# A change to a kernel

A Trainium2 kernel in raw Bass. Each change is traced through the code before it is run; then its result is given, and at the end why.

## The inputs

From the reference program:

~~~python
kernel_name = 'mk_hybrid_d2_jaxref_r4_1bf1d2'
~~~

The reference program's inputs, by name, type and shape:

~~~text
L0_attn_a_x: float32 [8, 512, 256]
L0_attn_a_Wq: float32 [256, 256]
L0_attn_a_Wk: float32 [256, 256]
L0_attn_a_Wv: float32 [256, 256]
L0_attn_a_Wproj: float32 [256, 256]
L0_attn_a_lq1: float32 [16]
L0_attn_a_lk1: float32 [16]
L0_attn_a_lq2: float32 [16]
L0_attn_a_lk2: float32 [16]
L0_attn_b_gamma_h: float32 [256]
L0_attn_b_wq_h: float32 [256, 512]
L0_attn_b_wkv_h: float32 [256, 1024]
L0_attn_b_wo_h: float32 [512, 256]
L0_attn_b_ln_g: float32 [256]
L0_attn_b_ln_b: float32 [256]
L0_attn_b_wqkv_l: float32 [256, 1536]
L0_attn_b_wo_l: float32 [512, 256]
L0_attn_b_rt_q: float32 [256]
L0_attn_b_rt_kv: float32 [256]
L0_ffn_router_w: float32 [256, 8]
L0_ffn_router_b: float32 [8]
L0_ffn_sw1: float32 [256, 512]
L0_ffn_sb1: float32 [512]
L0_ffn_sw2: float32 [512, 256]
L0_ffn_sb2: float32 [256]
L0_ffn_rw1: float32 [8, 256, 512]
L0_ffn_rb1: float32 [8, 512]
L0_ffn_rw2: float32 [8, 512, 256]
L0_ffn_rb2: float32 [8, 256]
L1_attn_a_W_in: float32 [1024, 256]
L1_attn_a_conv_w: float32 [512, 1, 4]
L1_attn_a_conv_b: float32 [512]
L1_attn_a_W_x: float32 [32, 512]
L1_attn_a_W_dt: float32 [16, 512]
L1_attn_a_b_dt: float32 [16]
L1_attn_a_A_log: float32 [16]
L1_attn_a_D: float32 [512]
L1_attn_a_W_out: float32 [256, 512]
L1_attn_b_Wq: float32 [256, 256]
L1_attn_b_bq: float32 [256]
L1_attn_b_Wk: float32 [256, 256]
L1_attn_b_bk: float32 [256]
L1_attn_b_Wv: float32 [256, 256]
L1_attn_b_bv: float32 [256]
L1_attn_b_Wo: float32 [256, 256]
L1_attn_b_bo: float32 [256]
L1_ffn_w_gate: float32 [704, 256]
L1_ffn_w_up: float32 [704, 256]
L1_ffn_w_down: float32 [256, 704]
~~~

## The kernel

This version passes the check below. Parts that the changes do not touch are left out, as marked.

~~~python
import math
from contextlib import ExitStack
import numpy as np
import concourse.bass as bass
from concourse import mybir
F32 = mybir.dt.float32
F32R = mybir.dt.float32r
BF16 = mybir.dt.bfloat16
U32 = mybir.dt.uint32
ALU = mybir.AluOpType
ACT = mybir.ActivationFunctionType
AX = mybir.AxisListType
P = 128
B, T, C = 8, 512, 256
NT = T // P
# ... lines 16 to 18 left out
def bcast(ap, axis, n):
    a = ap.unsqueeze(axis)
    shape = list(a.shape)
    shape[axis] = n
    return a.to_broadcast(shape)
# ... lines 24 to 35 left out
class Core:
    def __init__(self, nc, ctx):
        self.nc = nc
        self.res = ctx.enter_context(nc.sbuf_tensor("residual", [P, B, NT, C], F32))
        self.mv = ctx.enter_context(nc.sbuf_tensor("mean_var", [P, B, NT, 2], F32))
        self.rstd = ctx.enter_context(nc.sbuf_tensor("rstd", [P, B, NT], F32))
        self.std = ctx.enter_context(nc.sbuf_tensor("std", [P, B, NT], F32))
        self.mv1 = ctx.enter_context(nc.sbuf_tensor("mean_var_1", [P, NT, 2], F32))
        self.stats = ctx.enter_context(nc.sbuf_tensor("bn_stats", [P, NT, 6], F32))
# ... lines 45 to 60 left out
def std_of_tokens(core, act, std_ready):
    core.nc.scalar.activation(core.std[:, :, :], core.mv[:, :, :, 1], ACT.Sqrt, bias=core.eps[:, :],
                              scale=1.0).then_inc(std_ready, 1)
# ... lines 64 to 69 left out
        last = core.nc.vector.tensor_scalar(core.xn[:, t, :], core.res[:, b, t, :], core.mv[:, b, t, 0:1],
                                            core.rstd[:, b, t:t + 1], ALU.subtract, ALU.mult)
# ... lines 72 to 79 left out
DA_D = C // DA_H // 2
# ... lines 81 to 89 left out
def diff_attention(core, w, a, spill, beside, s_x, load_rows, load_tables):
# ... lines 91 to 107 left out
    pool_table = [(-29, "xhi", 0), (-26, "square", 0), (-25, "square", 1), (-24, "square", 2), (-23, "square", 3),
# ... lines 109 to 124 left out
    with own, ctx:
        def sb(name, shape, dt=F32):
            return ctx.enter_context(nc.sbuf_tensor("da_" + name, shape, dt))
# ... lines 128 to 148 left out
        s_mv, s_std, s_lam, s_ready, s_w, s_whi = (sem(x) for x in ("mv", "std", "lam", "ready", "w", "whi"))
# ... lines 150 to 161 left out
        def filled(eng, job):
            eng.wait_ge(s_odd, place[job] + 1)
        with nc.Block() as block:
            @block.sync
            def _(sp):
# ... lines 167 to 169 left out
                for b in range(B):
                    for i in range(CHUNKS):
# ... lines 172 to 175 left out
                        for par in range(2):
                            for slot, src in enumerate((hi, lo, hi) if i % 2 == 0 else (hi, hi, lo)):
                                rows = spill[i, par, DA_D * slot:DA_D * slot + DA_D]
# ... lines 179 to 274 left out
            def _(act):
                def exponentials(hv, u):
# ... lines 277 to 279 left out
                    for sub in range(2):
# ... lines 281 to 283 left out
                        nc.scalar.activation(pt[:, n % RING, c0:c1], ps[:, S_BANK + 2 * (unit % 2) + sub, 0:c1 - c0],
                                             ACT.Exp, scale=1.0 / math.sqrt(DA_D)).then_inc(s_e, 1)
# ... lines 286 to 325 left out
                def root(kind, b):
                    if kind == "row":
                        act.wait_ge(s_mv, b + 1)
                        nc.scalar.activation(core.std[:, b, :], core.mv[:, b, :, 1], ACT.Sqrt, bias=core.eps[:, :],
                                             scale=1.0).then_inc(s_std, 1)
                    elif kind == "rms":
                        act.wait_ge(s_sum, NT * (b + 1))
                        nc.scalar.activation(ssum[:, :, :], ssum[:, :, :], ACT.Sqrt, bias=core.rms_eps[:, :],
                                             scale=1.0 / DA_D).then_inc(s_rms, 1)
                    else:
                        act.wait_ge(s_var, b + 1)
                        nc.scalar.activation(var[:, :], var[:, :], ACT.Sqrt, bias=core.eps[:, :],
                                             scale=1.0 / 32).then_inc(s_std2, 1)
                act.wait_ge(s_lam, 1)
                nc.scalar.activation(lams[:, 2:4], lams[:, 0:2], ACT.Exp).then_inc(s_lam, 1)
# ... lines 341 to 356 left out
            def _(dve):
                def groups(x):
                    return x.rearrange("p (c d r) -> p c d r", d=DA_D, r=4)
                def empty(job):
# ... lines 361 to 382 left out
                    if kind == "out":
                        filled(dve, job)
                        nc.vector.tensor_tensor(core.res[:, b, 2 * i:2 * i + 2, :], bank.rearrange("p (t c) -> p t c", t=2),
                                                core.res[:, b, 2 * i:2 * i + 2, :], ALU.add).then_inc(free, 1)
# ... lines 387 to 415 left out
                def scaled(b, t):
                    nc.vector.tensor_tensor(groups(qk[:, t, :]), groups(qk[:, t, :]),
                                            bcast(srcp[:, t, :].rearrange("p (c r) -> p c r", r=4), 2, DA_D), ALU.mult).then_inc(s_qn, 1)
                def rope(b, t):
# ... lines 420 to 424 left out
                    nc.vector.tensor_tensor(qk[:, t, :], qk[:, t, :], rot[:, t % 2, :], ALU.add).then_inc(s_rope, 1)
# ... lines 426 to 441 left out
                def rescale(b, i):
                    dve.wait_ge(s_std2, b + 1)
                    nc.vector.reciprocal(mean[:, :], var[:, :])
# ... lines 445 to 447 left out
                    nc.vector.tensor_tensor(heads_of(b), heads_of(b), bcast(mean[:, :], 2, 32), ALU.mult).then_inc(s_ln, 1)
                jobs_of = {"stats": row_stats, "normal": normal, "xlo": low_x, "sum": sum_squares, "rms": rms, "scaled": scaled, "rope": rope,
                           "mean": mean_of, "centre": centre, "square": square, "var": variance, "scale": rescale}
# ... lines 451 to 474 left out
            def _(pool):
                def triangle(n):
# ... lines 477 to 479 left out
                    nc.gpsimd.tensor_tensor(three, three, bcast(w["da_tri"][:, :], 1, 3), ALU.mult).then_inc(s_tri, 1)
# ... lines 481 to 492 left out
                def swap(b, t):
# ... lines 494 to 499 left out
                    nc.gpsimd.tensor_tensor(rot[:, t % 2, :].rearrange("p (c a e) -> p c a e", a=2, e=32),
                                            halves[:, :, ::-1, :], bcast(w["da_sin"][:, t, :, :], 1, 8),
# ... lines 502 to 517 left out
NE, TOPK = 8, 2
# ... lines 519 to 522 left out
UNIT = T
UNITS = (TOPK * B * T + NE * (UNIT - 1)) // UNIT
SPARE = NE * REGION
SPARES = UNITS - TOPK * B * T // UNIT
ROWS = SPARE + SPARES * UNIT
class Choice:
    def __init__(self, core, w, space, tag):
        self.core, self.ys = core, w["moe_ys"]
        self.place = space.enter_context(core.nc.sbuf_tensor(f"{tag}_place", [P, B, NT, TOPK], U32))
        self.tw = space.enter_context(core.nc.sbuf_tensor(f"{tag}_tw", [P, B, NT, TOPK], F32))
    def gather(self, b, t, k, rows, done):
# ... lines 534 to 543 stand in the diff
    nc, ps = core.nc, core.ps
    XT_BANK, UP_BANK, ROUTE_BANK, Y_BANK = 0, 2, 5, 6
    items = [("shared" if b < shared_first else "route", b) for b in range(B)]
    items += [("pause", 0), ("pause", 1)] + [("unit", u) for u in range(UNITS)]
    items += [("shared", b) for b in range(shared_first, B)]
    N = len(items)
    RING = 5
    load_of, loads, number, turned = {}, [], {}, {}
    for i, (kind, n) in enumerate(items):
# ... lines 553 to 565 left out
    with own, ctx:
        def sb(name, shape, dt=F32):
            return ctx.enter_context(nc.sbuf_tensor(f"{tag}_" + name, shape, dt))
# ... lines 569 to 575 left out
        idf = sb("idf", [P, NT, TOPK])
        tw, place = choice.tw, choice.place
        oh = [sb(f"oh{k}", [P, NT, NE]) for k in range(TOPK)]
        chosen, before = sb("chosen", [P, NT, NE]), sb("before", [P, NT + 1, NE])
        b2 = sb("b2", [P, 2, C])
        placef = sb("placef", [P, NT, TOPK])
        rank, spot = sb("rank", [P, NT, NE]), sb("spot", [P, TOPK, NT, NE])
# ... lines 583 to 595 left out
        s_std, s_norm, s_xn, s_xT, s_xraw, s_xhi, s_xlo = (sem(n) for n in ("std", "norm", "xn", "xT", "xraw", "xhi", "xlo"))
# ... lines 597 to 604 left out
        per_batch = 16 * NT * TOPK
# ... lines 606 to 611 left out
        def free_slot(eng, i):
            j = i - RING
            if j >= 0:
                if j in turned:
                    eng.wait_ge(s_xT, turned[j] + 1)
                if j in routed:
                    b = routed[j]
                    eng.wait_ge(s_scatter[b % 2], per_batch * (b // 2 + 1))
        def rows_of(t, row):
            return t[bass.ds(row, UNIT), :].rearrange("(t p) c -> p t c", p=P)
        with nc.Block() as block:
# ... lines 623 to 677 left out
            def _(pe):
# ... lines 679 to 702 left out
                def ranks(b):
                    pe.wait_ge(s_wt, b + 1)
                    pe.wait_ge(s_xraw, min(b + 2, B))
                    here = ps[:, XT_BANK, 0:NT * NE]
# ... lines 707 to 755 left out
            def _(act):
                def normalise_rows(i):
                    b, k = items[i][1], normal_no[i]
                    free_slot(act, i)
                    for t in range(NT):
                        last = nc.scalar.activation(xr[slot(i)][:, t, :], core.res[:, b, t, :], ACT.Identity,
                                                    bias=shift[:, b, t:t + 1], scale=core.rstd[:, b, t:t + 1])
# ... lines 763 to 771 left out
                def exponentials(b):
                    act.wait_ge(s_lgs, b + 1)
                    nc.scalar.activation(lg[:, :, :], lg[:, :, :], ACT.Exp).then_inc(s_exp, 1)
                def hidden(i):
                    for m in range(HCH):
# ... lines 777 to 780 left out
                        nc.scalar.activation(h_raw[:, m % 2, :], ps[:, UP_BANK + n % 3, :], ACT.Gelu,
                                             bias=b1[:, load_of[i] % 2, m:m + 1]).then_inc(s_g, 1)
# ... lines 783 to 808 left out
            def _(dve):
# ... lines 810 to 908 left out
                def take(i):
# ... lines 910 to 918 left out
                    for half in range(2):
# ... lines 920 to 922 left out
                        if kind == "unit":
                            nc.vector.tensor_tensor(y[:, pair_of, :], bank, bcast(b2[:, load_of[i] % 2, :], 1, 2),
                                                    ALU.add).then_inc(s_sum, 1)
                        else:
                            nc.vector.tensor_tensor(core.res[:, n, pair_of, :], bank, core.res[:, n, pair_of, :],
                                                    ALU.add).then_inc(s_sum, 1)
# ... lines 929 to 984 left out
LB_H, LB_D, LB_W = 8, 64, 64
# ... lines 986 to 1002 left out
def routed_attention(core, w, a, choice, rounded):
# ... lines 1004 to 1033 left out
    with own, ctx:
        def sb(name, shape, dt=F32):
            return ctx.enter_context(nc.sbuf_tensor("lb_" + name, shape, dt))
# ... lines 1037 to 1046 left out
        fetched = [[x[:, t, :] for t in range(NT)] for x in (xl, hn)]
# ... lines 1048 to 1063 left out
        s_fetch, s_added, s_stats, s_root, s_scales, s_ready, s_ml, s_whi, s_wlo, s_wh = (
            sem(n) for n in ("fetch", "added", "stats", "root", "scales", "ready", "ml", "whi", "wlo", "wh"))
# ... lines 1066 to 1080 left out
        def filled(eng, job):
            eng.wait_ge(s_odd, place[job] + 1)
        with nc.Block() as block:
# ... lines 1084 to 1251 left out
            def _(act):
                def split_weights(i):
                    act.wait_ge(s_wl[i], 16)
                    nc.scalar.activation(wqkv[0][:, :, i * LB_I:(i + 1) * LB_I], raw_w[i], ACT.Copy,
                                         scale=(LB_D ** -0.5 if i == 0 else 1.0)).then_inc(s_whi, 1)
# ... lines 1257 to 1264 left out
                def empty(job):
# ... lines 1266 to 1286 left out
                    if kind == "x":
                        if b:
                            act.wait_ge(s_xlo, b)
                        nc.scalar.activation(raw[:, i, :], bank, ACT.Identity, bias=w["lb_lnb"][:, i:i + 1],
                                             scale=w["lb_lng"][:, i:i + 1]).then_inc(s_raw, 1)
# ... lines 1292 to 1346 left out
                def root(b):
                    act.wait_ge(s_stats, b + 1)
                    nc.scalar.activation(core.std[:, b, :], core.mv[:, b, :, 1], ACT.Sqrt, bias=core.eps[:, :], scale=1.0)
                    nc.scalar.activation(tmp[:, 0, :], tmp[:, 2, :], ACT.Sqrt, bias=core.eps[:, :], scale=1.0)
                    nc.scalar.activation(tmp[:, 1, :], tmp[:, 2, :], ACT.Sqrt, scale=float(C)).then_inc(s_root, 1)
# ... lines 1352 to 1365 left out
            def _(dve):
# ... lines 1367 to 1376 left out
                def reciprocals(n):
                    dve.wait_ge(s_e, n + 1)
                    nc.vector.reciprocal(rr[:, n % RING, :], sums[:, n % RING, :]).then_inc(s_r, 1)
# ... lines 1380 to 1385 left out
                def empty(job):
# ... lines 1387 to 1393 left out
                        dve.drain().then_inc(free, 1)
                    if kind == "y":
                        filled(dve, job)
                        nc.vector.tensor_tensor(core.res[:, b, 2 * i:2 * i + 2, :], bank.rearrange("p (t c) -> p t c", t=2),
                                                core.res[:, b, 2 * i:2 * i + 2, :], ALU.add).then_inc(free, 1)
                        if i == 1:
                            dve.drain()
                            token_stats(core, dve, b)
                def add(b, k):
# ... lines 1403 to 1409 stand in the diff
                    dve.drain()
                    nc.vector.tensor_scalar(tmp[:, 2, :], core.mv[:, b, :, 1], LN_EPS, None, ALU.add)
                    dve.drain()
                    nc.vector.reciprocal(tmp[:, 2, :], tmp[:, 2, :])
                    dve.drain()
                    nc.vector.tensor_tensor(tmp[:, 2, :], tmp[:, 2, :], core.mv[:, b, :, 1], ALU.mult).then_inc(s_stats, 1)
                def scales(b):
                    dve.wait_ge(s_root, b + 1)
                    nc.vector.reciprocal(core.rstd[:, b, :], core.std[:, b, :])
                    nc.vector.tensor_scalar(tmp[:, 1, :], tmp[:, 1, :], 1e-12, None, ALU.max)
                    dve.drain()
                    nc.vector.reciprocal(tmp[:, 0:2, :], tmp[:, 0:2, :])
                    dve.drain()
                    nc.vector.tensor_tensor(s1[:, b, :], core.rstd[:, b, :], tmp[:, 0, :], ALU.mult)
                    nc.vector.scalar_tensor_tensor(s2[:, b, :], core.rstd[:, b, :], float(C) ** 0.5, tmp[:, 1, :],
                                                   ALU.mult, ALU.mult).then_inc(s_scales, 1)
                    dve.drain()
                def dots(b):
                    if b >= 2:
                        filled(dve, ("row", b - 2, 1))
                    for r in range(2):
                        for t in range(NT):
                            nc.vector.scalar_tensor_tensor(junk[:, 0:C], core.res[:, b, t, :], core.mv[:, b, t, 0:1],
# ... lines 1433 to 1435 left out
                    nc.vector.tensor_tensor(scol[:, b % 2, :, :], scol[:, b % 2, :, :], bcast(core.rstd[:, b, :], 1, 2),
# ... lines 1437 to 1464 left out
                jobs_of = {"round": round_weights, "add": add, "stats": lambda b, i: stats(b), "scales": lambda b, i: scales(b),
# ... lines 1466 to 1468 left out
                for x in xT:
                    for c0 in (0, LB_W + T):
                        nc.vector.tensor_copy(x[:, :, c0:c0 + LB_W], bcast(junk[:, 0:LB_W], 1, 2))
# ... lines 1472 to 1496 left out
            def _(pool):
                def scale(n):
                    pool.wait_ge(s_r, n + 1)
                    nc.gpsimd.tensor_tensor(pq[:, n % RING, :, :], pq[:, n % RING, :, :],
                                            bcast(rr[:, n % RING, :], 2, 2 * P), ALU.mult).then_inc(s_p, 1)
                def fetch(b, n):
                    if n == 0 and b:
                        pool.wait_ge(s_added, 2 * b)
                        filled(pool, ("x", b - 1, 1))
                        pool.wait_ge(s_hn, b)
                    choice.gather(b, n // TOPK, n % TOPK, fetched, s_fetch)
                def normal_rows(b):
# ... lines 1509 to 1511 left out
                    for t in range(NT):
                        last = nc.gpsimd.tensor_scalar(xl[:, t, :], core.res[:, b, t, :], core.mv[:, b, t, 0:1],
                                                       s1[:, b, t:t + 1], ALU.subtract, ALU.mult)
                    last.then_inc(s_xl, 1)
                def heavy_rows(b):
                    for t in range(NT):
                        nc.gpsimd.tensor_scalar(hn[:, t, :], core.res[:, b, t, :], core.mv[:, b, t, 0:1],
# ... lines 1519 to 1551 left out
                jobs_of = {"fetch": fetch, "xl": lambda b, i: normal_rows(b), "hn": lambda b, i: heavy_rows(b),
# ... lines 1553 to 1557 left out
                for s in range(first_slot, last_slot):
                    if 0 <= s + 1 < NS:
                        scale(s + 1)
                    for kind, b, i in pool_jobs.get(s, ()):
                        jobs_of[kind](b, i)
MB_E, MB_N, MB_TAPS = 2 * C, 16, 4
MB_EC = MB_E // P
MB_LV = 7
def state_space(core, w, choice):
    nc, ps = core.nc, core.ps
    SLOTS = 3 * NT
    NODD, PAIR_BANK, STATE_BANK, Y_BANK = 3, 3, 5, 6
    HALO = MB_TAPS - 1
    table = [(-14, "x", 0), (-14, "x", 1), (-13, "xi", 0), (-13, "xi", 1), (-12, "xi", 2), (-12, "xi", 3),
             (-11, "z", 0), (-11, "z", 1), (-10, "z", 2), (-10, "z", 3), (-8, "dbc", 0), (-8, "ut", 0), (-7, "dt", 0),
             (-7, "ut", 1), (-6, "wb", 0), (-6, "ut", 2), (-5, "wc", 0), (-5, "ut", 3), (-2, "cd", 0), (-2, "bst", 0)]
    table += [(3 * i + 4, "turn", i) for i in range(NT)] + [(10, "out", 0), (15, "out", 1)]
    vector_table = [(-17, "add", 0), (-15, "scale", 0), (-12, "conv", 0), (-11, "conv", 1), (-11, "conv", 2), (-10, "conv", 3),
                    (-6, "delta", 0), (-5, "scan", 0), (-4, "state", 0), (-4, "cdp", 0), (-3, "parts", 0), (1, "parts", 1)]
    pool_table = [(-18, "fetch", 0)]
    scalar_table = [(-16, "root", 0), (-15, "normal", 0), (-11, "u", 0), (-11, "u", 1), (-10, "u", 2), (-9, "u", 3), (-6, "decay", 0), (-3, "parts", 0), (1, "parts", 1)]
    def spread(jobs):
        slots = {}
        for b in range(B):
            for at, kind, i in jobs:
                slots.setdefault(SLOTS * b + at, []).append((kind, b, i))
        return slots
    odd, vector_jobs, scalar_jobs, pool_jobs = (spread(x) for x in (table, vector_table, scalar_table, pool_table))
    order = [job for at in sorted(odd) for job in odd[at]]
    place = {job: n for n, job in enumerate(order)}
    first_slot, last_slot = min(pool_jobs), max(odd) + 1
    ctx = ExitStack()
    own = Semaphores(nc)
    with own, ctx:
        def sb(name, shape, dt=F32):
            return ctx.enter_context(nc.sbuf_tensor("mb_" + name, shape, dt))
        def sem(name):
            return own.named("mb_" + name)
        xi, uT, yT = sb("xi", [P, MB_EC, HALO + T]), sb("uT", [P, MB_EC, T]), sb("yT", [P, MB_EC, T])
# ... lines 1597 to 1604 left out
        fetched = [[xi[:, 2 * k + t // 2, HALO + t % 2 * C:HALO + (t % 2 + 1) * C] for t in range(NT)] for k in range(TOPK)]
        shift = sb("shift", [P, NT])
        na, dbc = sb("na", [P, 1]), sb("dbc", [3 * MB_N, T])
        s_A, s_odd, s_xn, s_xnT, s_xi, s_gz, s_cv, s_u, s_dbc, s_dt, s_bb, s_cc, s_ut, s_cd, s_bst, s_yT, s_res = (
            sem(x) for x in ("A", "odd_filled", "xn", "xnT", "xi", "gz", "cv", "u", "dbc", "dt", "bb", "cc", "ut", "cd",
                             "bst", "yT", "res"))
        s_ln, s_delta, s_dB, s_dA, s_cdp, s_bs, s_cf, s_cfv, s_cfa = (
            sem(x) for x in ("ln", "delta", "dB", "dA", "cdp", "bs", "cf", "cfv", "cfa"))
        s_fetch, s_added, s_stats, s_root, s_shift = (sem(x) for x in ("fetch", "added", "stats", "root", "shift"))
        s_p, s_mm, s_m, s_hp, s_h, s_yp, s_yr, s_y = (sem(x) for x in ("p", "mm", "m", "hp", "h", "yp", "yr", "y"))
        empty_by = {"x": (s_xnT, KC), "xi": (s_xi, MB_EC), "z": (s_gz, NT), "dbc": (s_dbc, 1), "dt": (s_dt, 1), "wb": (s_bb, 1), "wc": (s_cc, 1),
# ... lines 1616 to 1618 left out
        def filled(eng, job):
            eng.wait_ge(s_odd, place[job] + 1)
        def emptied(eng, job):
            kind, b, i = job
            done, n = empty_by[kind]
            eng.wait_ge(done, n * b + i + 1)
        with nc.Block() as block:
            @block.tensor
            def _(pe):
# ... lines 1628 to 1660 left out
                def fill(job):
# ... lines 1662 to 1670 left out
                    if kind == "xi":
# ... lines 1672 to 1679 left out
                    if kind == "dbc":
                        pe.wait_ge(s_u, MB_EC * (b + 1))
                        for m in range(MB_EC):
                            last = nc.tensor.matmul(bank[0:3 * MB_N, :], w["mb_wx"][:, m, :], uT[:, m, :],
                                                    start=(m == 0), stop=(m == MB_EC - 1))
# ... lines 1685 to 1688 left out
                    if kind == "ut":
                        pe.wait_ge(s_u, MB_EC * (b + 1))
                        for m in range(MB_EC):
# ... lines 1692 to 1702 left out
                    if kind == "turn":
                        pe.wait_ge(s_y, NT * b + i + 1)
                        for m in range(MB_EC):
                            last = nc.tensor.transpose(bank[:, m * P:(m + 1) * P], gz[b % 2][:, i, m * P:(m + 1) * P],
                                                       core.ident[:, :])
                    if kind == "out":
                        pe.wait_ge(s_yT, NT * b + 2 * i + 2)
                        for t in (2 * i, 2 * i + 1):
                            for m in range(MB_EC):
                                last = nc.tensor.matmul(bank[:, (t % 2) * C:(t % 2 + 1) * C], yT[:, m, t * P:(t + 1) * P],
                                                        w["mb_wout"][:, m, :], start=(m == 0), stop=(m == MB_EC - 1))
# ... lines 1714 to 1726 left out
            def _(act):
                def empty(job):
# ... lines 1729 to 1735 left out
                    if kind == "xi":
                        if b:
                            act.wait_ge(s_cv, MB_EC * (b - 1) + i + 1)
                        nc.scalar.copy(xi[:, i, HALO:HALO + T], bank).then_inc(s_xi, 1)
# ... lines 1740 to 1747 left out
                    if kind == "dt":
# ... lines 1749 to 1751 left out
                        nc.scalar.activation(ax[:, :], bank, ACT.Abs, bias=w["mb_bdt"][:, :])
                        nc.scalar.activation(rl[:, :], bank, ACT.Relu, bias=w["mb_bdt"][:, :]).then_inc(s_dt, 1)
                        act.drain()
                        nc.scalar.activation(ax[:, :], ax[:, :], ACT.Exp, scale=-1.0)
                        act.drain()
                        nc.scalar.activation(ax[:, :], ax[:, :], ACT.Ln, bias=core.one[:, :]).then_inc(s_ln, 1)
# ... lines 1758 to 1768 left out
                        nc.scalar.copy(ut[b % 2][:, i, :], bank).then_inc(s_ut, 1)
                    if kind == "bst":
                        if b:
                            act.wait_ge(s_hp, (NT - 1) * b)
                        nc.scalar.copy(bst[:, :, :], bank.rearrange("p (t q) -> p t q", t=NT)).then_inc(s_bst, 1)
                    if kind == "turn":
                        nc.scalar.copy(yT[:, :, i * P:(i + 1) * P],
                                       bank.rearrange("p (m q) -> p m q", m=MB_EC)).then_inc(s_yT, 1)
# ... lines 1777 to 1782 stand in the diff
                        act.wait_ge(s_cf, b)
                    nc.scalar.activation(dA[:, 1:T + 1], delta[:, :], ACT.Exp, scale=na[:, :]).then_inc(s_dA, 1)
                def parts(b, h):
                    act.wait_ge(s_cf, b + 1)
                    if b:
                        act.wait_ge(s_yp, NT * (b - 1) + 2 * h + 2)
                    cols = slice(2 * h * P, 2 * (h + 1) * P)
                    for g in range(4, 8):
                        last = nc.scalar.mul(cfm[:, g, cols], cf[:, cols], w["mb_group"][:, g:g + 1])
# ... lines 1792 to 1799 stand in the diff
                        filled(act, ("x", b - 1, KC - 1))
                    for t in range(NT):
                        last = nc.scalar.activation(core.xn[:, t, :], core.res[:, b, t, :], ACT.Identity,
                                                    bias=shift[:, t:t + 1], scale=core.rstd[:, b, t:t + 1])
# ... lines 1804 to 1809 stand in the diff
                    for job in odd.get(s, ()):
                        empty(job)
                    for kind, b, i in scalar_jobs.get(s, ()):
                        jobs_of[kind](b, i)
# ... lines 1814 to 1830 stand in the diff
                                                   ALU.mult, ALU.mult).then_inc(s_shift, 1)
                def conv(b, m):
                    dve.wait_ge(s_xi, MB_EC * b + m + 1)
                    if b:
                        filled(dve, ("ut", b - 1, NT - 1))
                    nc.vector.tensor_scalar(uT[:, m, :], xi[:, m, 0:T], w["mb_cw"][:, m, 0:1], None, ALU.mult)
                    for k in range(1, MB_TAPS):
                        dve.drain()
                        last = nc.vector.scalar_tensor_tensor(uT[:, m, :], xi[:, m, k:k + T], w["mb_cw"][:, m, k:k + 1],
                                                              uT[:, m, :], ALU.mult, ALU.add)
                    last.then_inc(s_cv, 1)
                def step(b, i):
                    dve.wait_ge(s_ln, b + 1)
                    nc.vector.tensor_tensor(delta[:, :], rl[:, :], ax[:, :], ALU.add).then_inc(s_delta, 1)
# ... lines 1845 to 1879 left out
                def empty(job):
# ... lines 1881 to 1885 left out
                    if kind == "out":
                        filled(dve, job)
                        pair_of = slice(2 * i, 2 * i + 2)
                        nc.vector.tensor_tensor(core.res[:, b, pair_of, :], bank.rearrange("p (t c) -> p t c", t=2),
                                                core.res[:, b, pair_of, :], ALU.add).then_inc(s_res, 1)
# ... lines 1891 to 1894 left out
                def tile_pairs(b, i):
                    n = NT * b + i
                    dve.wait_ge(s_p, n + 1)
                    here = ps[:, PAIR_BANK:PAIR_BANK + 2, :].rearrange("p a (l t) -> p (a l) t", t=P)[:, 0:MB_LV, :]
                    nc.vector.tensor_tensor(mm[:, :, :], here, w["mb_pairs"][:, :, :], ALU.mult).then_inc(s_mm, 1)
# ... lines 1900 to 1904 left out
                def tile_state(b, i):
# ... lines 1906 to 1910 left out
                    else:
                        nc.vector.scalar_tensor_tensor(hs[:, i % 2, :], hs[:, (i - 1) % 2, :], fw[:, i * P + P - 1:i * P + P],
                                                       ps[:, STATE_BANK, :], ALU.mult, ALU.add).then_inc(s_h, 1)
                def direct(b, i):
                    dve.wait_ge(s_ut, NT * b + i + 1)
                    nc.vector.scalar_tensor_tensor(v1[:, :], w["mb_d"][:, :], cd[:, b % 2, i:i + 1], ut[b % 2][:, i, :],
                                                   ALU.add, ALU.mult)
                def finish(b, i):
                    n = NT * b + i
                    dve.wait_ge(s_yp, n + 1)
                    nc.vector.tensor_tensor(v1[:, :], v1[:, :], ps[:, Y_BANK + i % 2, :], ALU.add).then_inc(s_yr, 1)
# ... lines 1922 to 1924 left out
                jobs_of = {"add": add, "scale": scale, "conv": conv, "delta": step, "scan": scan, "cdp": first_sum, "state": state,
                           "parts": parts}
                nc.vector.memset(xi[:, :, 0:HALO], 0.0)
# ... lines 1928 to 1941 left out
                        tile_pairs(n // NT, n % NT)
                    if r == 1 and 0 <= n < NT * B:
                        if n % NT < NT - 1:
                            tile_state(n // NT, n % NT)
                        direct(n // NT, n % NT)
                    for kind, b, i in vector_jobs.get(s, ()):
                        if kind != "conv":
                            jobs_of[kind](b, i)
            @block.gpsimd
# ... lines 1951 to 1961 stand in the diff
F4_I = 704
F4_IC = -(-F4_I // P)
F4_BLK = 16
F4_W = F4_I + C
F4_TILES = B * NT
def fp4_blocks(x):
    return x.rearrange("p n (k e) -> p (n k) e", e=F4_BLK)
def fp4_step(core, step, x, sc, inv, v, m):
# ... lines 1970 to 1974 left out
    if step == 2:
        return nc.vector.reciprocal(inv, sc)
    if step == 3:
        return nc.vector.scalar_tensor_tensor(fp4_blocks(v), fp4_blocks(x), 1.0 - 2.0 ** -23, bcast(inv, 2, F4_BLK),
# ... lines 1979 to 1983 left out
    if step == 6:
        return nc.vector.tensor_tensor(v, v, m, ALU.add)
    if step == 7:
        return nc.vector.tensor_tensor(v, v, m, ALU.subtract)
    return nc.vector.tensor_tensor(fp4_blocks(x), fp4_blocks(v), bcast(sc, 2, F4_BLK), ALU.mult)
# ... lines 1989 to 1993 left out
def fp4_weights(core, w):
# ... lines 1995 to 1997 left out
    with own, ctx:
# ... lines 1999 to 2002 left out
        with nc.Block() as block:
            @block.tensor
            def _(pe):
                done = 0
                pe.wait_ge(core.loaded["f4"], core.loads["f4"])
                for k, (key, _) in enumerate(kinds):
                    rows = F4_IC if k < 2 else KC
                    for i in range(rows):
# ... lines 2011 to 2047 left out
class FeedForward:
    def __init__(self, core, w, ctx, own, tag, tiles, turned_outside):
        self.core, self.w, self.nc, self.ps = core, w, core.nc, core.ps
        self.res = core.res[:, :, :, :].rearrange("p b t c -> p (b t) c")
        self.mv = core.mv[:, :, :, :].rearrange("p b t k -> p (b t) k")
        self.rstd = core.rstd[:, :, :].rearrange("p b t -> p (b t)").unsqueeze(2)
# ... lines 2054 to 2061 left out
    def tiles(core, ctx, tag):
        def sb(name, shape):
            return ctx.enter_context(core.nc.sbuf_tensor(tag + name, shape, F32))
# ... lines 2065 to 2125 left out
    def roots(self, act, b0, b1):
        core = self.core
        self.nc.scalar.activation(core.std[:, b0:b1, :], core.mv[:, b0:b1, :, 1], ACT.Sqrt, bias=core.eps[:, :],
                                  scale=1.0).then_inc(self.s_std, 1)
    def normalised(self, act, t, k):
        if not self.known(t, 2 + self.outside):
            act.wait_ge(self.s_xTp, t - 1 - self.outside)
        self.nc.scalar.activation(self.xn[:, k, :], self.res[:, t, :], ACT.Identity, bias=self.shift[:, t, :],
                                  scale=self.rstd[:, t, :]).then_inc(self.s_xn, 1)
# ... lines 2135 to 2143 left out
    def act_step(self, act, t, k):
# ... lines 2145 to 2156 left out
        nc.scalar.copy(self.res[:, t, :], ps[:, 3, 0:C]).then_inc(self.s_res, 1)
# ... lines 2158 to 2163 left out
        core, nc = self.core, self.nc
# ... lines 2165 to 2184 left out
    def statistics(self, dve, t):
        core, nc = self.core, self.nc
# ... lines 2187 to 2191 left out
        nc.vector.tensor_copy(self.mv[:, t, :], core.mv1[:, 0, :]).then_inc(self.s_rows, 1)
# ... lines 2193 to 2204 left out
AB_D = C // AB_H
AB_ROWS = 48
AB_SPAN = AB_ROWS + 1
# ... lines 2208 to 2211 left out
class Halves:
    def __init__(self, core, ctx, i):
        def sb(name, shape):
            return ctx.enter_context(core.nc.sbuf_tensor(f"ab_{name}{i}", shape, F32R))
        self.q = sb("qT", [P, 2, 4, T])
        self.k = sb("kT", [P, 4, T])
def full_attention(core, w, x, ctx, own, rings, scratch, late, first_ffn, last_ffn):
# ... lines 2219 to 2247 left out
    if True:
        def sb(name, shape, dt=F32):
            return ctx.enter_context(nc.sbuf_tensor("ab_" + name, shape, dt))
# ... lines 2251 to 2256 left out
        std, rstd = sb("std", [P, B, NT]), sb("rstd", [P, B, NT])
        s_std, s_rstd, s_rows, s_xn, s_xnT, s_qf, s_t2, s_hl, s_rows48, s_bo = (
            sem(n) for n in ("std", "rstd", "rows", "xn", "xnT", "qf", "t2", "hl", "rows48", "bo"))
# ... lines 2260 to 2277 left out
        def weights(eng):
            eng.wait_ge(core.loaded["ab"], core.loads["ab"])
        if True:
# ... lines 2281 to 2379 left out
            def act_roots(act, b0, b1):
                nc.scalar.activation(std[:, b0:b1, :], core.mv[:, b0:b1, :, 1], ACT.Sqrt, bias=core.eps[:, :],
                                     scale=1.0).then_inc(s_std, 1)
            def act_slots(act, lo, hi):
                def empty(kind, b, i):
# ... lines 2385 to 2391 left out
                    if kind == "qk":
# ... lines 2393 to 2396 left out
                        nc.scalar.activation(qf[:, i % 2, :], bank, ACT.Identity,
                                             bias=w["ab_bqk"][:, ch:ch + 1]).then_inc(s_qf, 1)
# ... lines 2399 to 2415 left out
                    if kind == "heads":
                        act.wait_ge(s_odd, u + 1)
                        nc.scalar.activation(outT[:, i, :], bank, ACT.Identity,
                                             bias=w["ab_bv"][:, i:i + 1]).then_inc(s_free, 1)
                if lo == part.first_slot:
                    weights(act)
                for s in range(lo, hi):
                    if 0 <= s < NS:
# ... lines 2424 to 2426 left out
                        nc.scalar.activation(pt[:, s % RING, :], ps[:, EXP_BANK + s % 3, :], ACT.Exp,
                                             scale=AB_D ** -0.5).then_inc(s_e, 1)
# ... lines 2429 to 2452 left out
            def dve_slots(dve, lo, hi):
                def empty(kind, b, i):
                    bank = ps[:, ODD_BANK, :]
                    u = place[kind, b, i]
                    if kind == "back":
# ... lines 2458 to 2463 left out
                        nc.vector.tensor_tensor(att[:, :, 4 * i:4 * i + 4, :], sums[:, :, :, 0:AB_D],
                                                bcast(rr[:, :, :], 3, AB_D), ALU.mult).then_inc(s_free, 1)
                    if kind == "out":
                        dve.wait_ge(s_odd, u + 1)
                        dve.wait_ge(s_bo, b + 1)
                        nc.vector.tensor_tensor(core.res[:, b, 2 * i:2 * i + 2, :],
                                                bank.rearrange("p (t c) -> p t c", t=2),
                                                core.res[:, b, 2 * i:2 * i + 2, :], ALU.add).then_inc(s_free, 1)
# ... lines 2472 to 2505 left out
            def pool_program(pool):
# ... lines 2507 to 2517 left out
                def normal(b):
# ... lines 2519 to 2528 left out
                    nc.gpsimd.tensor_tensor(core.res[:, b, :, :], core.res[:, b, :, :], bcast(w["ab_bo"][:, :], 1, NT),
                                            ALU.add).then_inc(s_bo, 1)
# ... lines 2531 to 2545 left out
                def stack(b, i):
                    n, here = 4 * b + i, 2 * b + i // 2
                    half = rings[here % AB_RING]
                    pool.wait_ge(s_spill[n % 2], spill_all * (n // 2 + 1))
                    if here < AB_RING:
                        pool.wait_ge(s_clear[here], 16 * 6)
                    else:
                        pool.wait_ge(s_s, (here - AB_RING + 1) * NI // 2)
                    for par in range(2):
                        rows = slice(64 * par, 64 * par + AB_SPAN)
# ... lines 2556 to 2598 left out
            def sp_program(sp):
# ... lines 2600 to 2606 left out
                def spill(n):
# ... lines 2608 to 2610 left out
                    for par in range(2):
                        for slot, src in enumerate((hi, lo, hi) if n % 2 == 0 else (hi, hi, lo)):
                            rows = x["ab_spill"][n % 2, par, AB_D * slot:AB_D * slot + AB_D]
# ... lines 2614 to 2628 left out
def last_stages(core, w, x, store):
# ... lines 2630 to 2634 left out
    with own, ctx:
        def sb(name, shape, dt=F32):
            return ctx.enter_context(nc.sbuf_tensor("ab_" + name, shape, dt))
# ... lines 2638 to 2740 left out
def network(nc, a, out, stages=range(1, 9)):
    ctx = ExitStack()
    with ctx:
        core = Core(nc, ctx)
        core.eps = ctx.enter_context(nc.sbuf_tensor("ln_eps", [P, 1], F32))
        core.rms_eps = ctx.enter_context(nc.sbuf_tensor("rms_eps", [P, 1], F32))
        core.one = ctx.enter_context(nc.sbuf_tensor("one", [P, 1], F32))
        core.loaded, core.loads, w = {}, {}, {}
# ... lines 2749 to 2763 left out
        def issue(eng, what):
            name, moves = what
            for dst, src in moves:
                eng.dma_start(dst, src).then_inc(core.loaded[name], 16)
# ... lines 2768 to 2774 left out
        w["moe_xs"] = nc.dram_tensor("moe_xs", (ROWS, C), F32).ap()
        w["moe_ys"] = nc.dram_tensor("moe_ys", (ROWS, C), F32).ap()
# ... lines 2777 to 2788 left out
        with nc.Block() as block:
            @block.sync
            def _(sp):
                with nc.allow_non_contiguous_dma(reason="small tables"):
                    sp.dma_start(core.res[:, 0, :, :], x_v[:, 0, :, :]).then_inc(s_x[0], 16)
# ... lines 2794 to 2801 left out
        def load_rows(sp):
            for b in range(1, B):
                sp.dma_start(core.res[:, b, :, :], x_v[:, b, :, :]).then_inc(s_x[b], 16)
# ... lines 2805 to 2807 left out
        def clear_regions(sp, part=0, parts=1):
            sp.wait_ge(s_zero, 1)
            blocks = ROWS // UNIT
            for k in range(part * 2 * blocks // parts, (part + 1) * 2 * blocks // parts):
                rows = (w["moe_xs"], w["moe_ys"])[k // blocks][k % blocks * UNIT:(k % blocks + 1) * UNIT, :]
                sp.dma_start(rows.rearrange("(p k r) c -> p k (r c)", p=P, r=2), bcast(zero[:, :], 1, 2)).then_inc(s_clear, 16)
# ... lines 2814 to 2891 left out
        def store(sp, b):
            sp.dma_start(out_v[:, b, :, :], core.res[:, b, :, :]).then_inc(s_out, 16)
# ... lines 2894 to 2995 left out
~~~

## The check

Each version is built for the chip and then run in the instruction-level simulator with its race detector on. The run must end, and the outputs must be finite and agree with the reference within bounds. A version can fail by a data race, a semaphore race, a deadlock, NaN or inf, wrong values, a read of memory that it has not written, or a refusal by the build. The simulator fills memory that was never written with NaN and refuses most reads of bytes that still belong to an earlier tile. The race detector takes semaphore waits and drains, with what follows from them, as order. Queue order serves between TensorE's matmuls and transposes, except in the row-tile case below; on another engine it does not order a compute instruction's write after an earlier compute instruction's read, whatever the distance. It also counts as data races, when nothing orders them, two engines on one PSUM bank and 32-partition quadrant, reads included; two matmuls from different row tiles of one tiling mode into one bank and quadrant; and two Pool instructions in which different Q7 cores both read or both write the same 16 partitions, the cores being counted from each operand's start partition. A wait on an engine's compute instruction covers its earlier compute instructions. Most reads of SBUF or PSUM bytes last written under another tensor's name are refused, padding included.

## Change 1, to the kernel above

~~~diff
--- before.py
+++ after.py
@@ -534,10 +534,10 @@
         self.core.nc.gpsimd.indirect_dma_start(
             rows[k][t], None, self.ys[:, :],
             bass.IndirectOffsetOnAxis(ap=self.place[:, b, t, k:k + 1], axis=0)).then_inc(done, 16)
-    def add(self, b, k, rows):
-        nc, res = self.core.nc, self.core.res
+    def add(self, eng, b, k, rows):
+        res = self.core.res
         for t in range(NT):
-            last = nc.vector.scalar_tensor_tensor(res[:, b, t, :], rows[k][t], self.tw[:, b, t, k:k + 1],
+            last = eng.scalar_tensor_tensor(res[:, b, t, :], rows[k][t], self.tw[:, b, t, k:k + 1],
                                                   res[:, b, t, :], ALU.mult, ALU.add)
         return last
 def experts(core, w, a, tag, choice, load_next=None, shared_first=B):
@@ -1403,7 +1403,7 @@
                     if k == 0:
                         dve.wait_ge(s_fetch, 16 * TOPK * NT * (b + 1))
                     dve.drain()
-                    choice.add(b, k, fetched).then_inc(s_added, 1)
+                    choice.add(nc.vector, b, k, fetched).then_inc(s_added, 1)
                 def stats(b):
                     dve.drain()
                     token_stats(core, dve, b)
@@ -1777,6 +1777,8 @@
                 def u(b, m):
                     act.wait_ge(s_cv, MB_EC * b + m + 1)
                     nc.scalar.activation(uT[:, m, :], uT[:, m, :], ACT.Silu, bias=w["mb_cb"][:, m:m + 1]).then_inc(s_u, 1)
+                    if m == MB_EC - 1:
+                        nc.scalar.preload_act_table_set("natural_log_exp_and_others")
                 def decay(b, i):
                     act.wait_ge(s_delta, b + 1)
                     if b:
@@ -1792,8 +1794,9 @@
                     last.then_inc(s_cfa, 1)
                 def root(b, i):
                     act.wait_ge(s_stats, b + 1)
-                    nc.scalar.activation(core.std[:, b, :], core.mv[:, b, :, 1], ACT.Sqrt, bias=core.eps[:, :],
-                                         scale=1.0).then_inc(s_root, 1)
+                    nc.scalar.activation(core.std[:, b, :], core.mv[:, b, :, 1], ACT.Ln, bias=core.eps[:, :], scale=1.0)
+                    act.drain()
+                    nc.scalar.activation(core.rstd[:, b, :], core.std[:, b, :], ACT.Exp, scale=-0.5).then_inc(s_root, 1)
                 def normal(b, i):
                     act.wait_ge(s_shift, b + 1)
                     if b:
@@ -1804,6 +1807,7 @@
                     last.then_inc(s_xn, 1)
                 jobs_of = {"root": root, "normal": normal, "u": u, "decay": decay, "parts": parts}
                 act.wait_ge(core.loaded["mb"], core.loads["mb"])
+                nc.scalar.preload_act_table_set("natural_log_exp_and_others")
                 nc.scalar.activation(na[:, :], w["mb_alog"][:, :], ACT.Exp).then_inc(s_A, 1)
                 act.wait_ge(s_A, 2)
                 for s in range(first_slot, last_slot):
@@ -1814,17 +1818,11 @@
             @block.vector
             def _(dve):
                 def add(b, i):
-                    dve.wait_ge(s_fetch, 16 * TOPK * NT * (b + 1))
-                    for k in range(TOPK):
-                        dve.drain()
-                        choice.add(b, k, fetched).then_inc(s_added, 1)
-                    dve.drain()
+                    dve.wait_ge(s_added, TOPK * (b + 1))
                     token_stats(core, dve, b)
                     dve.drain().then_inc(s_stats, 1)
                 def scale(b, i):
                     dve.wait_ge(s_root, b + 1)
-                    nc.vector.reciprocal(core.rstd[:, b, :], core.std[:, b, :])
-                    dve.drain()
                     if b:
                         dve.wait_ge(s_xn, b)
                     nc.vector.scalar_tensor_tensor(shift[:, :], core.mv[:, b, :, 0], -1.0, core.rstd[:, b, :],
@@ -1951,11 +1949,15 @@
             def _(pool):
                 def fetch(b, i):
                     if b:
-                        pool.wait_ge(s_added, 2 * b)
                         pool.wait_ge(s_cv, MB_EC * b)
                     for t in range(NT):
                         for k in range(TOPK):
                             choice.gather(b, t, k, fetched, s_fetch)
+                    pool.wait_ge(s_fetch, 16 * TOPK * NT * (b + 1))
+                    for k in range(TOPK):
+                        pool.drain()
+                        choice.add(nc.gpsimd, b, k, fetched).then_inc(s_added, 1)
+                    pool.drain()
                 for s in range(first_slot, last_slot):
                     for kind, b, i in pool_jobs.get(s, ()):
                         fetch(b, i)
~~~

### Trace

1. Hunks in order.
- `Choice.add` gains `eng`. It touches `res[:, b, t, :]`, `rows[k][t]` and `tw[:, b, t, k:k+1]`.
- `routed_attention.add` passes `nc.vector`.
- `u` adds a table preload after m=3.
- `root` becomes Ln into `core.std`, an `act.drain()`, then Exp into `core.rstd` with `s_root`.
- A preload is added before the `na` Exp.
- The vector `add` loses the `s_fetch` wait, the adds and their drains, and gains `s_added >= TOPK*(b+1)`. `scale` loses the reciprocal and a drain.
- Pool `fetch` loses the `s_added` wait, and gains an `s_fetch` wait, drains and the adds.

2. Signature. The printed callers are `choice.add(nc.vector, b, k, fetched)` in `routed_attention` and `choice.add(nc.gpsimd, b, k, fetched)` in `state_space`. Both match `(eng, b, k, rows)`. `nc` vanishes from the body and nothing in the body uses it now. The first caller issues what it issued before.

3. Pool counts. `per batch` there are NT*TOPK = 8 gathers, each adding 16, so 128.
- b=0: no `s_cv` wait, 8 gathers, then `pool.wait_ge(s_fetch, 128)`. All eight transfers must be complete to reach 128, because none for b=1 has been issued. Drain, four k=0 adds with the last raising `s_added` to 1, drain, four k=1 adds raising it to 2, drain.
- b=3: `s_cv >= 12`, `s_fetch >= 512`, and `s_added` ends at 8.
- b=7: `s_cv >= 28`, `s_fetch >= 1024`, and `s_added` ends at 16.

The vector waits are 2, 8 and 16 for those batches. Only Pool increments `s_added`, so no other increment can meet them.

4. Could the gathers of b+1 overwrite `xi` while batch b's adds still read it? The removed `s_added` wait guarded this. Now the reader is Pool itself, and `fetch` ends with `pool.drain()` before any later gather is issued. That orders read before overwrite. The other readers of `xi` are the convolutions of batch b, held by `pool.wait_ge(s_cv, MB_EC * b)` with b advanced by one.

5. Could the Activation copy `nc.scalar.copy(xi[:, i, HALO:HALO + T], bank)` overwrite rows that Pool's adds still read? The "xi" job depends on the normalised rows. `normal` waits `s_shift`, `scale` waits `s_root`, `root` waits `s_stats`, and the vector drain carrying `s_stats` follows `dve.wait_ge(s_added, TOPK * (b + 1))`. `root(b)` at 12b-16 also precedes the "xi" jobs at 12b-13 in the Activation program. The chain therefore covers both adds, k=1 included.

6. Read after write in `res` on Pool: the k=0 write and k=1 read of `res[:, b, t, :]` have `pool.drain()` between them. Within one k the four t use disjoint slices. Every operand starts at partition 0, so core k of Pool keeps its own 16 partitions in every instruction; the cross-core hazard stated by the Trainium skill on the GPSIMD engine does not arise. `xi`, `res` and `tw` are SBUF tensors, and Pool may not touch PSUM; no PSUM is named.

7. Is the operation legal on Pool? The old code shows `nc.gpsimd.tensor_scalar` with pointer scalars and `nc.gpsimd.tensor_tensor`, but no printed `nc.gpsimd.scalar_tensor_tensor`. The operands are F32, one `[P, 1]` scalar plus two SBUF tensors, with mult and add. The Trainium skill does not say whether Pool accepts this fused form. That stays open as a build risk; no printed line refuses it.

8. Vector side. `add` now goes from the wait straight into `token_stats`, without a drain before it. What might race with it? It reads `res[:, b]`, which only Pool wrote in this stage before this point, and the wait covers those writes. Its scratch in `core.stats` was last used in this stage by an earlier batch's `token_stats`, in `add` or in "out", followed by a `dve.drain()`. The body of `token_stats` is left out, and its inner drains are untouched. The "out" add writes other batches' `res` slices; batch b's own "out" comes at 12b+10, after `add(b)` at 12b-17.

9. `scale`. It read `core.rstd` written by the vector reciprocal, hence the old drain. Now `dve.wait_ge(s_root, b + 1)` meets the Exp that writes `core.rstd[:, b, :]`. `core.mv` was drained in `add`. The write of `shift` is held by `s_xn >= b`, so the readers of batch b-1 are finished. The drain went together with the write it served.

10. `root`. Ln writes `core.std[:, b, :]`, `act.drain()` follows, and Exp reads it. The value is exp(-0.5*ln(var+eps)) = 1/sqrt(var+eps), in the same bytes that the reciprocal filled. `normal` reads `core.rstd` after `s_shift`, which follows the vector wait on `s_root`, so Activation's own write is ordered too. Each b writes a distinct slice, and the only `std` reader, the vector reciprocal, is gone. The accuracy is about 165 ULP for exp, near 2e-5 relative, small for a normalisation; Ln's argument is at least eps, hence finite.

11. Preloads. The named set holds exp and ln by the Trainium skill's ScalarE page. After `u(b,3)` at 12b-9 come the dt functions at about 12b-7, decay at 12b-6 and `root(b+1)` at 12b-4. Silu returns at 12b+1 and needs another set. Does anything force Silu to run under the exp set? The page says the back end puts a load before each activation that needs one. A preload writes no tensor and has no semaphore, so no count shifts. Whether the builder accepts the method by this name is not shown by any printed line.

12. Deadlock. `fetch(b)` waits for conv(b-1), which the vector engine runs at slots 12b-24 to 12b-22, before `add(b)` at 12b-17. Conv(b-1) needs "xi" of b-1, which needs `s_added >= 2b`, given by `fetch(b-1)`. No wait points forward. The pool table holds only "fetch", so blocking Pool on its own transfers starves no other printed job.

13. Halo. The vector memset covers `xi[:, :, 0:HALO]`, columns 0 to 2. The gathered rows span columns 3 to 514: k=0 in chunks 0 and 1, k=1 in 2 and 3. They are disjoint from the memset. Every byte that Pool reads was written by the gathers under the `xi` name.

14. Weighing. No race, count error or cycle was found. The riskiest new access is Pool's read of the gathered `xi` rows, with the next gather behind it. `pool.wait_ge(s_fetch, 16 * TOPK * NT * (b + 1))` closes the first half and the trailing `pool.drain()` the second. The remaining doubt is a build refusal of the fused operation on Pool, ranked ahead of any accuracy trouble. The forecast is that the version passes.

Verdict before the run: it passes the check (chance of passing: 66 in 100).

### Result

The version was refused by the build.

~~~text
ValueError: I-35541: Engine Pool is invalid for TensorScalarPtr instruction. Must be DVE. A scalar_tensor_tensor runs only on the Vector engine (DVE), and the compiler refuses the program. Use nc.vector.scalar_tensor_tensor
  line 1948, in state_space: @block.gpsimd
  line 1963, in _: fetch(b, i)
  line 1959, in fetch: choice.add(nc.gpsimd, b, k, fetched).then_inc(s_added, 1)
  line 540, in add: last = eng.scalar_tensor_tensor(res[:, b, t, :], rows[k][t], self.tw[:, b, t, k:k + 1],
~~~

## Trying a fix

Step 7 left this open: I-35541 refuses `eng.scalar_tensor_tensor` at line 540 when line 1959 passes `nc.gpsimd`. Pool needs `tensor_scalar` and `tensor_tensor`, with a drain between them. Placing the pair in `fetch` leaves the legal vector caller alone.

~~~diff
--- before.py
+++ after.py
@@ -1956,6 +1956,11 @@
                     pool.wait_ge(s_fetch, 16 * TOPK * NT * (b + 1))
                     for k in range(TOPK):
+                        for t in range(NT):
+                            nc.gpsimd.tensor_scalar(fetched[k][t], fetched[k][t], choice.tw[:, b, t, k:k + 1], None, ALU.mult)
+                    for k in range(TOPK):
                         pool.drain()
-                        choice.add(nc.gpsimd, b, k, fetched).then_inc(s_added, 1)
+                        for t in range(NT):
+                            last = nc.gpsimd.tensor_tensor(core.res[:, b, t, :], fetched[k][t], core.res[:, b, t, :], ALU.add)
+                        last.then_inc(s_added, 1)
                     pool.drain()
                 for s in range(first_slot, last_slot):
~~~

Both operations have printed Pool uses. The `s_fetch` wait precedes the in-place scaling, a drain separates scaling from the adds, and another separates the two adds into `res`. `s_added` still rises twice a batch, and the last drain closes the new `xi` writes before the next gathers. No memory is added. The remaining risks are the single-scalar form on Pool and a fault in the Ln and Exp root that the refusal hid; neither looks likely. Chance of passing: 82 in 100.

The patched version passed the check.

The run confirms that Pool's block builds with the two plain forms, single-pointer `tensor_scalar` included, and that the Ln and Exp `root` and the preloads pass the check; the patched version was not run on a chip. The patch cures the fault for the check. It gives up the fused operation and writes the products back into `xi`. `Choice.add` keeps an `eng` argument that its one printed caller fills with `nc.vector`. Neither drain was tested alone.

## Why change 1 failed

The rule that decides the case is the builder's, taken from its message: the fused three-input form may be issued on the Vector engine alone, whatever its operands, counts or ordering. Before the change the body of `add` named `nc.vector` itself, so both callers issued it there whatever block they stood in. Making the engine an argument removed that protection.

On a chip. The build refuses this version, so no program exists and nothing reaches a chip.

The trace in hindsight. Step 7 reached the right place and stopped short. It noted "no printed `nc.gpsimd.scalar_tensor_tensor`" and named a build risk, yet step 14 still forecast a pass, with 66 given.

The printed code pointed the other way. Every printed `scalar_tensor_tensor` is on `nc.vector`, while Pool's printed elementwise work is `tensor_tensor` and `tensor_scalar`. In `normal_rows` Pool uses `tensor_scalar` with two pointer scalars, so pointer scalars alone were no evidence that the three-input form is accepted there. That is a strong hint, not proof; the refusal itself is the builder's rule.

A smaller slip: step 8's "12b+10" names only the first "out" job, the second being at 12b+15. The ordering findings of steps 3 to 6 were not tested by the refused build. The patched version keeps their waits and adds a write of `xi` on Pool, and it passed with the race detector on.

To carry over. When a change moves an instruction to another engine, by an argument or by a direct call, check that exact instruction on that engine. In this case `scalar_tensor_tensor` is refused on Pool, though `tensor_scalar` with one pointer scalar and `tensor_tensor` pass there in the patched version.
